# A change to a kernel

A Trainium2 kernel in raw Bass. Each change is traced through the code before it is run; then its result is given, and at the end why.

## The inputs

The reference program's inputs, by name, type and shape:

~~~text
x: float32 [1, 256, 256]
ctx_768: float32 [1, 4096, 192]
mask_1x1xSxS2_bk0: bool [1, 1, 256, 4096]
L0_xattn_ln_gamma: float32 [256]
L0_xattn_ln_beta: float32 [256]
L0_xattn_Wq: float32 [256, 1024]
L0_xattn_Wkv: float32 [192, 2048]
L0_xattn_Wo: float32 [1024, 256]
L0_xattn_bo: float32 [256]
L0_attn_Wqkv_w: float32 [768, 256]
L0_attn_Wqkv_b: float32 [768]
L0_attn_proj: float32 [24, 16]
L0_attn_out_w: float32 [256, 256]
L0_attn_out_b: float32 [256]
L0_ffn_w_q: float32 [2048, 256]
L0_ffn_keys: float32 [8, 64, 2, 128]
L0_ffn_expert_down: float32 [4096, 256]
L0_ffn_expert_up: float32 [4096, 256]
L0_ffn_norm_w: float32 [256]
L1_xattn_Wq: float32 [256, 256]
L1_xattn_bq: float32 [256]
L1_xattn_Wk: float32 [192, 256]
L1_xattn_bk: float32 [256]
L1_xattn_Wv: float32 [192, 256]
L1_xattn_bv: float32 [256]
L1_attn_wq: float32 [256, 256]
L1_attn_bq: float32 [256]
L1_attn_wk: float32 [256, 256]
L1_attn_bk: float32 [256]
L1_attn_wv: float32 [256, 256]
L1_attn_bv: float32 [256]
L1_attn_wo: float32 [256, 256]
L1_attn_bo: float32 [256]
L1_ffn_W_gate_router: float32 [256, 8]
L1_ffn_expert_bias: float32 [8]
L1_ffn_Wg: float32 [8, 256, 192]
L1_ffn_Wu: float32 [8, 256, 192]
L1_ffn_Wd: float32 [8, 192, 256]
L1_ffn_Wg_s: float32 [256, 192]
L1_ffn_Wu_s: float32 [256, 192]
L1_ffn_Wd_s: float32 [192, 256]
~~~

## The kernel

This version passes the check below. Parts that the changes do not touch are left out, as marked.

~~~python
from contextlib import ExitStack
import numpy as np
import concourse.bass as bass
from concourse import mybir
ACT = mybir.ActivationFunctionType
ALU = mybir.AluOpType
AX = mybir.AxisListType
F32 = mybir.dt.float32
BF16 = mybir.dt.bfloat16
U32 = mybir.dt.uint32
I32 = mybir.dt.int32
U8 = mybir.dt.uint8
P = 128
T = 256
TT = T // P
D = 256
DC = D // P
# ... lines 18 to 30 left out
FF, MOE = 192, 8
FALL = (MOE + 1) * FF
FT = (FALL + P - 1) // P
REM = FF - P
MOE_ORDER = (0, 1, 9, 2, 3, 10, 4, 5, 11, 6, 7, 12, 13, 8)
# ... lines 36 to 45 stand in the diff
    def __call__(self, ins):
        self.n += 1
        ins.then_inc(self.sem, 1)
        self.eng.wait_ge(self.sem, self.n)
def build(nc, a, out):
    with ExitStack() as ctx:
        def sb(name, shape, dt=F32):
            return ctx.enter_context(nc.sbuf_tensor(name, shape, dt))
        def sem(name):
            return ctx.enter_context(nc.semaphore(name))
        bank = [ctx.enter_context(nc.psum_tensor(f"bank{i}", [P, 512], F32)) for i in range(8)]
        ident = sb("ident", [P, P])
        turns = sb("turns", [P, XH])
        ones = sb("ones", [P, P])
        x_res = sb("x_res", [P, TT, D])
        xn = sb("xn", [P, TT, D])
        xnT = sb("xnT", [P, DC, T])
# ... lines 63 to 68 left out
        columns = sb("columns", [P, len(COLUMNS) * DC])
        rows = sb("rows", [P, len(ROWS) * D])
        def column(name, c):
            k = COLUMNS.index(name) * DC + c
            return columns[:, k:k + 1]
        def row(name):
            k = ROWS.index(name) * D
            return rows[:, k:k + D].unsqueeze(1).to_broadcast([P, TT, D])
        region_a = sb("region_a", [P, 14336])
        region_g = sb("region_g", [P, 8192])
# ... lines 79 to 82 left out
        o_acc = region_g[:, 0:2048].rearrange("p (m n) -> p m n", m=XP)
        prob = region_g[:, 2048:4096].rearrange("p (b e k) -> p b e k", b=2, e=2)
        mask_w = region_g[:, 6144:8192]
        oT = region_g[:, 2048:4096].rearrange("p (c n) -> p c n", c=8)
# ... lines 87 to 103 left out
        def part(region, at, size):
            return region[:, at:at + size]
# ... lines 106 to 120 left out
        att_flat = part(region_g, 4160, TT * D).rearrange("p (t n) -> p t n", t=TT)
        attT = sb("attT", [P, DC, T])
# ... lines 123 to 157 left out
        q4T = part(region_g, 0, 512).rearrange("p (c n) -> p c n", c=DC)
        qk_a = part(region_g, 512, T)
        qk_b = part(region_g, 768, P)
        p4 = part(region_g, 1024, 2048).rearrange("p (b k) -> p b k", b=2)
        p4T = part(region_g, 3072, 2048).rearrange("p (b k) -> p b k", b=2)
        o4 = part(region_g, 5120, TT * CD).rearrange("p (t d) -> p t d", t=TT)
        o4T_a = part(region_g, 5504, T)
        o4T_b = part(region_g, 5760, T)[0:CD - P + 1]
# ... lines 166 to 169 left out
        nm4_new = sb("nm4_new", [P, TT])
        diff4 = sb("diff4", [P, UNITS])
        alpha4 = sb("alpha4", [P, UNITS])
        sum4 = sb("sum4", [P, UNITS, 2])
# ... lines 174 to 184 stand in the diff
        wu6 = part(region_u, DC * FALL, DC * FALL).rearrange("p (c n) -> p c n", c=DC)
        wd6 = part(region_a, 0, FT * D).rearrange("p (m n) -> p m n", m=FT)
        wr6 = part(region_a, FT * D + FALL, DC * MOE).rearrange("p (c n) -> p c n", c=DC)
        ebias6 = part(region_a, FT * D + FALL + 16, MOE)
        iota6 = part(region_a, FT * D + FALL + 24, MOE)
        silu6 = part(region_g, 4096, 4 * T).rearrange("p (b n) -> p b n", b=4)
        h6 = part(region_g, 512, FT * T).rearrange("p (m n) -> p m n", m=FT)
# ... lines 192 to 217 left out
        x_in, ident_in, columns_in, weights_in, mask_in, small_in, wkv_in, wo_in = (
            sem(n) for n in ("x_in", "ident_in", "columns_in", "weights_in", "mask_in", "small_in", "wkv_in", "wo_in"))
        rows_in, bias_added = sem("rows_in"), sem("bias_added")
        ctx_landed = sem("ctx_landed")
        dve_step = sem("dve_step")
        consts_set = sem("consts_set")
        blocks_seen, blocks_counted, range_set = sem("blocks_seen"), sem("blocks_counted"), sem("range_set")
        xn_ready, xnT_psum, xnT_ready = sem("xn_ready"), sem("xnT_psum"), sem("xnT_ready")
        q_psum, q_ready = sem("q_psum"), sem("q_ready")
        bias_ready, kv_psum, k_ready, v_ready = (
            sem(n) for n in ("bias_ready", "kv_psum", "k_ready", "v_ready"))
        s_ready, nm_blk_ready, nm_ready, diff_ready, prob_ready, alpha_ready = (
            sem(n) for n in ("s_ready", "nm_blk_ready", "nm_ready", "diff_ready", "prob_ready", "alpha_ready"))
        pT_psum, pT_even, pT_odd, o_psum, o_scaled, o_added = (
            sem(n) for n in ("pT_psum", "pT_even", "pT_odd", "o_psum", "o_scaled", "o_added"))
        l_scaled, l_added, run_kept = sem("l_scaled"), sem("l_added"), sem("run_kept")
        l_ready, lT_psum, lT_ready, recip_psum, pick_in = (
            sem(n) for n in ("l_ready", "lT_psum", "lT_ready", "recip_psum", "pick_in"))
        oT_ready, y_psum, x_ready = sem("oT_ready"), sem("y_psum"), sem("x_ready")
        var_ready, root_ready = sem("var_ready"), sem("root_ready")
        stored = sem("stored")
        late_w_in, ctxT_in, ctx_rows_in, masks5_in, moe_in, moe_small_in = (
            sem(n) for n in ("late_w_in", "ctxT_in", "ctx_rows_in", "masks5_in", "moe_in", "moe_small_in"))
        q4_psum, q4_ready, qk4_psum, qk4_ready = (
            sem(n) for n in ("q4_psum", "q4_ready", "qk4_psum", "qk4_ready"))
        s4_psum, nm4_ready, diff4_ready, p4_ready, alpha4_ready, p4T_psum, p4T_ready0, p4T_ready1, o4_psum, o4_added = (
# ... lines 244 to 249 stand in the diff
            sem(n) for n in ("qkv5_psum", "qkv5_ready", "s5_psum", "s5_ready", "p5_ready", "p5T_psum", "p5T_ready",
                             "o5_psum"))
        router_psum, router_exp, up6_psum, silu_ready, h6_ready, down6_psum, expert_added = (
            sem(n) for n in ("router_psum", "router_exp", "up6_psum", "silu_ready", "h6_ready",
                             "down6_psum", "expert_added"))
        up_in = sem("up_in")
        sim_in, experts_in, wsim_psum, wsim_ready, iota_in = (
            sem(n) for n in ("sim_in", "experts_in", "wsim_psum", "wsim_ready", "iota_in"))
        sim_psum, down_psum, gelu_ready, chosen_ready, chosenT_psum = (
            sem(n) for n in ("sim_psum", "down_psum", "gelu_ready", "chosen_ready", "chosenT_psum"))
        hit_ready, hot_ready, mixw_psum, hidden_ready = (
            sem(n) for n in ("hit_ready", "hot_ready", "mixw_psum", "hidden_ready"))
        lin_in, norm_done = sem("lin_in"), sem("norm_done")
        qk2_psum, q2_ready, k2_ready, v2_psum, v2_ready = (
            sem(n) for n in ("qk2_psum", "q2_ready", "k2_ready", "v2_psum", "v2_ready"))
        fq_psum, fk_psum, k_maxed, k_stab_ready, fq_arg, fk_arg, fq_ready, fk_ready = (
            sem(n) for n in ("fq_psum", "fk_psum", "k_maxed", "k_stab_ready", "fq_arg", "fk_arg", "fq_ready", "fk_ready"))
        pvhT_ready, turned_psum = sem("pvhT_ready"), sem("turned_psum")
        s2_psum, s2_ready, p2_ready, p2T_psum, p2T_even, p2T_odd, pv2_psum = (
            sem(n) for n in ("s2_psum", "s2_ready", "p2_ready", "p2T_psum", "p2T_even", "p2T_odd", "pv2_psum"))
        fT_psum, fqT_ready, fkT_ready, mix_psum, mix_ready, hv_psum = (
            sem(n) for n in ("fT_psum", "fqT_ready", "fkT_ready", "mix_psum", "mix_ready", "hv_psum"))
        gap_ready, gap_exp, att_ready, attT_psum, attT_ready = (
            sem(n) for n in ("gap_ready", "gap_exp", "att_ready", "attT_psum", "attT_ready"))
        norms = [0]
        def refine_rstd(dve, step):
            step(nc.vector.reciprocal(rstd[:, :], root[:, :]))
            step(nc.vector.scalar_tensor_tensor(newton[:, :], var[:, :], -0.5, rstd[:, :], ALU.mult, ALU.mult))
            step(nc.vector.tensor_tensor(newton[:, :], newton[:, :], rstd[:, :], ALU.mult))
            step(nc.vector.scalar_tensor_tensor(rstd[:, :], newton[:, :], 1.5, rstd[:, :], ALU.add, ALU.mult))
# ... lines 280 to 282 left out
        def layer_norm(dve, step, src, dst, after):
            for t in range(TT):
                ins = nc.vector.bn_stats(bn[:, t], src(t))
            step(ins)
            for t in range(TT):
                ins = nc.vector.bn_aggr(mv[:, t], bn[:, t])
            step(ins)
            nc.vector.tensor_scalar(var[:, :], mv[:, :, 1], *SCALE_AND_EPS[norms[0]], ALU.mult, ALU.add).then_inc(var_ready, 1)
            norms[0] += 1
            dve.wait_ge(root_ready, norms[0])
            refine_rstd(dve, step)
            for t in range(TT):
                ins = nc.vector.tensor_scalar(dst[:, t], src(t), mv[:, t, 0:1], rstd[:, t:t + 1],
                                              ALU.subtract, ALU.mult)
                ins.then_inc(after, 1)
        def within(b, last):
            return nc.s_assert_within(b, 0, last)
        def kept(t):
            return x_res[:, t]
        def summed(banks):
            return lambda t: bank[banks[t]][:, 0:D]
# ... lines 304 to 306 left out
        def turn_xn(pe, nth, into, spare=0, spare_bank=7):
            for k in range(spare):
                nc.tensor.transpose(bank[spare_bank][:, k % 4 * P:(k % 4 + 1) * P], ident[:, :], ident[:, :])
            for t in range(TT):
                pe.wait_ge(xn_ready, TT * (nth - 1) + t + 1)
                for c in range(DC):
                    mm = nc.tensor.transpose(into[c][:, t * P:(t + 1) * P],
                                             xn[:, t, c * P:(c + 1) * P], ident[:, :])
                    if t == TT - 1:
                        mm.then_inc(xnT_psum, 1)
        def turn_and_project(pe, nth, src, banks, w, into):
            add_residual(into)
            pe.wait_ge(att_ready, nth)
            for c in range(DC):
                for t in range(TT):
                    mm = nc.tensor.transpose(bank[banks[c]][:, t * P:(t + 1) * P], src[:, t, c * P:(c + 1) * P],
                                             ident[:, :])
                mm.then_inc(attT_psum, 1)
            pe.wait_ge(attT_ready, 2 * nth)
            for t in range(TT):
                for c in range(DC):
                    mm = nc.tensor.matmul(bank[into[t]][:, 0:D], lhsT=attT[:, c, t * P:(t + 1) * P], rhs=w[:, c, :],
                                          start=False, stop=c == DC - 1)
            mm.then_inc(y_psum, 1)
# ... lines 331 to 335 left out
        def keep_first(act, nth, banks):
            act.wait_ge(xn_ready, TT * nth - 1)
            nc.scalar.copy(x_res[:, 0], bank[banks[0]][:, 0:D]).then_inc(x_ready, 1)
        def keep_second(banks):
            nc.vector.tensor_copy(x_res[:, 1], bank[banks[1]][:, 0:D]).then_inc(x_ready, 1)
        block = ctx.enter_context(nc.Block())
        @block.sync
        def _(sp):
            sp.dma_start(x_res[:, :, :], a["x"].rearrange("(t p) d -> p t d", p=P)).then_inc(x_in, 16)
            sp.dma_start(ident[:, :], a["ident"]).then_inc(ident_in, 16)
# ... lines 346 to 364 left out
            sp.dma_start(rows[:, :], a["rows"].partition_broadcast(P)).then_inc(rows_in, 16)
# ... lines 366 to 369 left out
            for dst, name in ((wqk2, "wqk2"), (wv2, "wv2"), (wo2, "wo2")):
                sp.dma_start(dst, a[name].rearrange("(c p) n -> p c n", p=P)).then_inc(lin_in, 16)
            for dst, name in ((proj, "proj"), (minus_half, "minus_half"), (mixT, "mixT"), (qk_bias[:, :], "qk_bias")):
                sp.dma_start(dst, a[name]).then_inc(lin_in, 16)
# ... lines 374 to 379 left out
            sp.wait_ge(x_ready, 3)
# ... lines 381 to 393 left out
            for w, name in enumerate(("wq5", "wk5", "wv5", "wo5")):
                sp.dma_start(w5[:, w], a[name].rearrange("(c p) n -> p c n", p=P)).then_inc(late_w_in, 16)
            sp.wait_ge(x_ready, 5)
            sp.dma_start(keep5, a["keep5"].rearrange("p (t n) -> p t n", t=TT)).then_inc(masks5_in, 16)
# ... lines 398 to 406 left out
            for t in range(TT):
                sp.wait_ge(x_ready, 10 + t)
                sp.dma_start(out.rearrange("(t p) d -> p t d", p=P)[:, t], x_res[:, t, :]).then_inc(stored, 16)
            sp.wait_ge(stored, 32)
        @block.tensor
        def _(pe):
# ... lines 413 to 424 left out
            for m in range(8):
                dst = bank[4 + m // 2][:, (m % 2) * T:(m % 2 + 1) * T]
# ... lines 427 to 535 left out
            mm.then_inc(y_psum, 1)
# ... lines 537 to 555 left out
            for t in range(TT):
                dst = bank[0][:, t * D:(t + 1) * D]
# ... lines 558 to 576 left out
            for x2, sq, ready, psum, first in ((q2T, q2sq, q2_ready, fq_psum, 2), (k2T, k2sq, k2_ready, fk_psum, 0)):
# ... lines 578 to 580 left out
                for t in range(TT):
                    for c in range(4):
                        dst = bank[first + t][:, c * P:(c + 1) * P]
# ... lines 584 to 665 left out
            pe.wait_ge(bias_added, 2)
# ... lines 667 to 669 left out
            pe.wait_ge(x_ready, 3)
            for t in range(TT):
                for half in range(2):
                    for c in range(DC):
                        mm = nc.tensor.matmul(bank[2 + 2 * t + half][:, :], lhsT=xnT[:, c, t * P:(t + 1) * P],
# ... lines 675 to 678 left out
            for e in range(ET):
# ... lines 680 to 682 left out
                for c in range(DC):
                    mm = nc.tensor.matmul(bank[(6, 7, 0, 1)[b % 4]][:, (e % 2) * T:(e % 2 + 1) * T],
                                          lhsT=downT[:, c, e * P:(e + 1) * P], rhs=xnT[:, c, :],
# ... lines 686 to 688 left out
                if e == ET - 7:
                    pe.wait_ge(chosen_ready, 3)
                    for k in range(3):
                        mm = nc.tensor.transpose(bank[2][:, k * P:(k + 1) * P], chosen[:, k, :], ident[:, :])
# ... lines 693 to 710 left out
            pe.wait_ge(hidden_ready, 2 + P // GS)
            pe.wait_ge(up_in, 32)
            for t in range(TT):
                for e in range(ET):
# ... lines 715 to 722 stand in the diff
                for c in range(DC):
                    mm = nc.tensor.matmul(bank[2][:, m * T:(m + 1) * T], lhsT=wq4[:, c, m * P:(m + 1) * P],
                                          rhs=xnT[:, c, :], start=c == 0, stop=c == DC - 1)
            mm.then_inc(q4_psum, 1)
# ... lines 727 to 796 left out
            for t in range(TT):
                mm = nc.tensor.transpose(bank[0][:, t * P:(t + 1) * P], o4[:, t, 0:P], ident[:, :])
            mm.then_inc(o4T_psum, 1)
            for t in range(TT):
                mm = nc.tensor.transpose(bank[1][0:CD - P, t * P:(t + 1) * P], o4[:, t, P:CD], ident[:, :])
            mm.then_inc(o4T_psum, 1)
            pe.wait_ge(o4T_ready, 2)
            for t in range(TT):
                nc.tensor.matmul(bank[2 + t][:, 0:D], lhsT=o4T_a[:, t * P:(t + 1) * P], rhs=wv4a,
                                 start=False, stop=False)
# ... lines 807 to 849 stand in the diff
            pe.wait_ge(moe_small_in, 48)
            for t in range(TT):
                for c in range(DC):
                    mm = nc.tensor.matmul(bank[2][:, t * MOE:(t + 1) * MOE], lhsT=xnT[:, c, t * P:(t + 1) * P],
# ... lines 854 to 856 left out
            def gate_and_up(n):
# ... lines 858 to 861 left out
                for w, at in ((wg6, 0), (wu6, T)):
                    for c in range(DC):
                        mm = nc.tensor.matmul(bank[b][0:size, at:at + T], lhsT=w[:, c, m * P:m * P + size],
                                              rhs=xnT[:, c, :], start=c == 0, stop=c == DC - 1)
# ... lines 866 to 882 left out
            def down_shared():
                pe.wait_ge(h6_ready, FT)
                pe.wait_ge(expert_added, 3)
                for t in range(TT):
                    nc.tensor.matmul(bank[ACCS[0][t]][:, 0:D], lhsT=h6[:, MOE, t * P:(t + 1) * P], rhs=wd6[:, MOE, :],
                                     start=True, stop=False)
                    nc.tensor.matmul(bank[ACCS[0][t]][:, 0:D], lhsT=h6[0:REM, FT - 1, t * P:(t + 1) * P],
                                     rhs=wd6[0:REM, FT - 1, :], start=False, stop=True).then_inc(y_psum, 1)
# ... lines 891 to 896 left out
        def _(act):
# ... lines 898 to 900 left out
            for c in range(DC):
                nc.scalar.activation(xnT[:, c, :], bank[c][:, 0:T], ACT.Identity, bias=column("L0_xattn_ln_beta", c),
                                     scale=column("L0_xattn_ln_gamma", c)).then_inc(xnT_ready, 1)
# ... lines 904 to 915 left out
            with act.Fori(0, n_blocks) as i:
# ... lines 917 to 919 left out
                def copy_keys(p):
                    act.wait_ge(kv_psum, base8 + (p + 1))
                    nc.scalar.copy(keys[:, p, :], bank[2 * slot_of("kv", p)][:, :]).then_inc(k_ready, 1)
# ... lines 923 to 958 left out
            nc.scalar.copy(xnT[:, 0, :], bank[0][:, 0:T]).then_inc(xnT_ready, 1)
            for m in range(4):
                act.wait_ge(qk2_psum, 3 + m // 2)
                ins = nc.scalar.activation(k2T[:, m, :], bank[4 + m // 2][:, (m % 2) * T:(m % 2 + 1) * T], ACT.Identity,
                                           bias=qk_bias[:, 4 + m:5 + m], scale=0.5).then_inc(k2_ready, 1)
# ... lines 964 to 969 left out
            def copy_features(nth, first, fT, ready):
                for k in range(2):
                    act.wait_ge(fT_psum, nth + k)
                    nc.scalar.activation(fT[:, 2 * k:2 * k + 2, :],
                                         bank[first + k][:, :].rearrange("p (c n) -> p c n", c=2),
                                         ACT.Identity, bias=qk_bias[:, 8:9]).then_inc(ready, 1)
# ... lines 976 to 983 left out
            def copy_p2T(c, g):
# ... lines 985 to 987 left out
                nc.scalar.copy(p2T[c % 2][:, g, :], bank[0][:, :]).then_inc(p2T_even, 1)
            def copy_values(c):
                act.wait_ge(hv_psum, c + 1)
                nc.scalar.copy(pvhT[:, c], bank[2 + c % 2][:, :].rearrange("p (w n) -> p w n", w=2)
# ... lines 992 to 1012 left out
            act.wait_ge(attT_psum, 1)
            nc.scalar.copy(attT[:, 0, :], bank[0][:, 0:T]).then_inc(attT_ready, 1)
            take_root(act, 3)
            keep_first(act, 3, (2, 3))
            act.wait_ge(xnT_psum, 5)
            nc.scalar.activation(xnT[:, 0, :], bank[0][:, 0:T], ACT.Copy, scale=column("L0_ffn_norm_w", 0)
                                 ).then_inc(xnT_ready, 1)
            for b in range(ET // 2):
                act.wait_ge(down_psum, b + 1)
                nc.scalar.activation(hidden[:, 2 * b:2 * b + 2, :],
# ... lines 1023 to 1031 stand in the diff
                t = u % TT
                act.wait_ge(nm4_ready, u + 1)
                if u >= 2:
                    act.wait_ge(p4T_psum, 2 * (u - 1))
                for half in range(2):
                    nc.scalar.activation(p4[:, u % 2, half * 512:(half + 1) * 512], bank[2 * (u % 2) + half][:, :],
                                         ACT.Exp, bias=shift4[:, t:t + 1], accum_out=sum4[:, u, half:half + 1]
# ... lines 1039 to 1041 left out
            def copy_p4T(u):
# ... lines 1043 to 1045 left out
                nc.scalar.copy(p4T[:, u % 2, 0:512], bank[4][:, :]).then_inc(p4T_ready0, 1)
# ... lines 1047 to 1049 left out
            for i in range(1, UNITS // TT):
                for t in range(TT):
                    exps4(TT * i + t)
                for t in range(TT):
                    copy_p4T(TT * i + t)
# ... lines 1055 to 1075 stand in the diff
            nc.scalar.activation(r6[:, 0, :, 0:MOE], bank[2][:, 0:TT * MOE].rearrange("p (t e) -> p t e", t=TT),
                                 ACT.Exp, scale=-1.0).then_inc(router_exp, 1)
            for n, m in enumerate(MOE_ORDER):
                size = min(P, FALL - m * P)
                act.wait_ge(up6_psum, n + 1)
# ... lines 1081 to 1085 left out
        def _(dve):
# ... lines 1087 to 1094 left out
            def add_bias(name):
                nc.vector.tensor_tensor(x_res[:, :, :], x_res[:, :, :], row(name), ALU.add).then_inc(bias_added, 1)
# ... lines 1097 to 1102 left out
            def find_range():
# ... lines 1104 to 1108 left out
                step(nc.vector.tensor_tensor(ends.rearrange("p (k b) -> p k b", k=2),
                                             counted.unsqueeze(1).to_broadcast([1, 2, NBLK]),
                                             blk_ends[:, :].rearrange("p (k b) -> p k b", k=2), ALU.mult))
                step(nc.vector.tensor_reduce(both, ends.rearrange("p (k b) -> p k b", k=2), AX.X, ALU.min))
                step(nc.vector.tensor_scalar(begin, both[:, 0:1], float(NBLK), float(NBLK - 1), ALU.add, ALU.min))
                step(nc.vector.tensor_tensor(minus_n, begin, both[:, 1:2], ALU.add))
                step(nc.vector.tensor_scalar(rng[:, 3 * NBLK + 4:3 * NBLK + 5], minus_n, -1.0, 1.0, ALU.mult, ALU.max))
# ... lines 1116 to 1128 left out
            def add_sums(p, base8, base16):
                m, nth = p % XP, base8 + (p + 3)
                dve.wait_ge(alpha_ready, base16 + (2 * p + 6))
                nc.vector.tensor_tensor(l_run[:, m], l_run[:, m], alpha[:, m, :, :, 0], ALU.mult).then_inc(l_scaled, 1)
                dve.wait_ge(l_scaled, nth)
                nc.vector.tensor_tensor(l_run[:, m], l_run[:, m], l_blk[:, m], ALU.add).then_inc(l_added, 1)
            def add_values(p, base8):
# ... lines 1136 to 1140 left out
                nc.vector.tensor_tensor(o_acc[:, m, :], o_acc[:, m, :], turned[:, 0:T], ALU.add).then_inc(o_added, 1)
            with dve.Fori(0, n_blocks) as i:
# ... lines 1143 to 1146 left out
                nc.vector.tensor_scalar(bias_h[:, :, :], mask_b[:, :, bass.ds(at, BLK)], -1.0, -MASKED,
                                        ALU.add, ALU.mult).then_inc(bias_ready, 1)
# ... lines 1149 to 1209 left out
            dve.wait_ge(y_psum, 1)
            dve.wait_ge(bias_added, 1)
            for t in range(TT):
                ins = nc.vector.tensor_tensor(x_res[:, t], x_res[:, t], bank[4 + t][:, 0:D], ALU.add)
            ins.then_inc(x_ready, 1)
            dve.wait_ge(x_ready, 1)
# ... lines 1216 to 1222 left out
            nc.vector.tensor_copy(xnT[:, 1, :], bank[1][:, 0:T]).then_inc(xnT_ready, 1)
            for m in range(4):
                dve.wait_ge(qk2_psum, 1 + m // 2)
                nc.vector.tensor_scalar(q2T[:, m, :], bank[2 + m // 2][:, (m % 2) * T:(m % 2 + 1) * T], 0.5,
                                        qk_bias[:, m:m + 1], ALU.mult, ALU.add).then_inc(q2_ready, 1)
            dve.wait_ge(q2_ready, 4)
            nc.vector.tensor_tensor(q2sq, q2T, q2T, ALU.mult).then_inc(q2_ready, 1)
# ... lines 1230 to 1311 left out
            ins.then_inc(att_ready, 1)
            dve.wait_ge(attT_psum, 2)
            nc.vector.tensor_copy(attT[:, 1, :], bank[1][:, 0:T]).then_inc(attT_ready, 1)
            dve.wait_ge(y_psum, 2)
# ... lines 1316 to 1318 left out
            nc.vector.tensor_scalar(xnT[:, 1, :], bank[1][:, 0:T], column("L0_ffn_norm_w", 1), None, ALU.mult
                                    ).then_inc(xnT_ready, 1)
# ... lines 1321 to 1353 left out
            for k in range(2):
                for t in range(TT):
# ... lines 1356 to 1361 left out
                    step(nc.vector.tensor_reduce(side[:, k, t, :], pick, AX.X, ALU.add))
            step(nc.vector.scalar_tensor_tensor(expert, side[:, 0], float(NK), side[:, 1], ALU.mult, ALU.add))
# ... lines 1364 to 1378 left out
            def one_hots(g, n, at):
                def over(k, size):
                    return chosen_h[:, k, bass.ds(at, GS)].unsqueeze(1).to_broadcast([P, size, GS])
# ... lines 1382 to 1384 left out
                for w in range(3):
                    ins = nc.vector.tensor_tensor(hot_hi[:, g, w], hit_hi[:, g], over(2 + w, ET), ALU.mult)
                ins.then_inc(hot_ready, 1)
            def weigh(g, n, at):
                dve.wait_ge(mixw_psum, n + n)
                for t in range(TT):
                    own = hidden[:, :, bass.ds(at + t * P, GS)]
                    ins = nc.vector.tensor_tensor(own, bank[2 + 2 * g + t][:, :].rearrange("p (h s) -> p h s", h=ET),
                                                  own, ALU.mult)
# ... lines 1394 to 1398 left out
                one_hots(1, two + 2, at + GS)
                weigh(0, two + 1, at)
                one_hots(0, two + 3, at + 2 * GS)
                weigh(1, two + 2, at + GS)
# ... lines 1403 to 1408 stand in the diff
            nc.vector.memset(o4T_b[CD - P:CD - P + 1], 1.0).then_inc(ones4_set, 1)
            nc.vector.memset(nm4_run[:, :], 3e38)
            nc.vector.memset(l4[:, :], 0.0)
            step(nc.vector.memset(o4, 0.0))
            dve.wait_ge(xnT_psum, 8)
            nc.vector.tensor_copy(xnT[:, 1, :], bank[1][:, 0:T]).then_inc(xnT_ready, 1)
            dve.wait_ge(q4_psum, 1)
            for m in range(DC):
                nc.vector.tensor_scalar(q4T[:, m, :], bank[2][:, m * T:(m + 1) * T], column("L1_xattn_bq", m), None,
                                        ALU.add).then_inc(q4_ready, 1)
# ... lines 1419 to 1422 left out
            def maxima4(u):
# ... lines 1424 to 1431 left out
                nc.vector.tensor_scalar(shift4[:, t:t + 1], nm4_new[:, t:t + 1], q_bk4[:, t:t + 1], q_bk4[:, t:t + 1],
                                        ALU.subtract, ALU.add).then_inc(nm4_ready, 1)
# ... lines 1434 to 1443 left out
            def add_values4(u):
# ... lines 1445 to 1447 left out
                nc.vector.scalar_tensor_tensor(o4[:, t, :], o4[:, t, :], alpha4[:, u:u + 1], bank[6 + u % 2][:, 0:CD],
                                               ALU.mult, ALU.add).then_inc(o4_added, 1)
            def add_sums4(u):
                t = u % TT
                dve.wait_ge(alpha4_ready, u + 1)
                step(nc.vector.scalar_tensor_tensor(l4[:, t:t + 1], l4[:, t:t + 1], alpha4[:, u:u + 1],
                                                    sum4[:, u, 0:1], ALU.mult, ALU.add))
                step(nc.vector.tensor_tensor(l4[:, t:t + 1], l4[:, t:t + 1], sum4[:, u, 1:2], ALU.add))
# ... lines 1456 to 1468 left out
            step(nc.vector.reciprocal(l4[:, :], l4[:, :]))
            dve.wait_ge(o4_added, UNITS)
            for t in range(TT):
                nc.vector.tensor_scalar(o4[:, t, :], o4[:, t, :], l4[:, t:t + 1], None, ALU.mult).then_inc(o4_normed, 1)
            dve.wait_ge(o4T_psum, 2)
            nc.vector.tensor_copy(o4T_b[0:CD - P], bank[1][0:CD - P, 0:T]).then_inc(o4T_ready, 1)
            dve.wait_ge(y_psum, 4)
            layer_norm(dve, step, summed((2, 3)), xn, after=xn_ready)
# ... lines 1477 to 1508 stand in the diff
            dve.wait_ge(router_exp, 1)
            score, biased, best2, chosen1, weight = (r6[:, k, :, 0:MOE] for k in (0, 1, 2, 3, 5))
            step(nc.vector.tensor_scalar(score, score, 1.0, None, ALU.add))
            step(nc.vector.reciprocal(score, score))
            step(nc.vector.tensor_tensor(biased, score, ebias6.unsqueeze(1).to_broadcast([P, TT, MOE]), ALU.add))
# ... lines 1514 to 1523 left out
            for t in range(TT):
                ins = nc.vector.scalar_tensor_tensor(chosen1[:, t], iota6, best2[:, t, 1:2], chosen1[:, t],
                                                     ALU.is_equal, ALU.add)
            step(ins)
            step(nc.vector.tensor_tensor(chosen1, chosen1, score, ALU.mult))
            step(nc.vector.tensor_reduce(r6_s[:, :], chosen1, AX.X, ALU.add))
            step(nc.vector.tensor_scalar(r6_s[:, :], r6_s[:, :], 1e-20, None, ALU.add))
            step(nc.vector.reciprocal(r6_s[:, :], r6_s[:, :]))
            for t in range(TT):
                ins = nc.vector.tensor_scalar(weight[:, t], chosen1[:, t], r6_s[:, t:t + 1], None, ALU.mult)
            step(ins)
            def gated(n):
# ... lines 1536 to 1538 left out
                nc.vector.tensor_tensor(h6[0:size, m, :], bank[RING[n % 4]][0:size, T:2 * T], silu6[0:size, n % 4, :],
                                        ALU.mult).then_inc(h6_ready, 1)
            def add_pair(j):
                dve.wait_ge(down6_psum, j + 1)
                for t in range(TT):
                    ins = nc.vector.scalar_tensor_tensor(x_res[:, t], bank[ACCS[j % 2][0]][:, t * D:(t + 1) * D],
                                                         weight[:, t, 2 * j:2 * j + 1], x_res[:, t],
                                                         ALU.mult, ALU.add)
                step(ins)
                for t in range(TT):
                    ins = nc.vector.scalar_tensor_tensor(x_res[:, t], bank[ACCS[j % 2][1]][:, t * D:(t + 1) * D],
                                                         weight[:, t, 2 * j + 1:2 * j + 2], x_res[:, t],
                                                         ALU.mult, ALU.add)
                ins.then_inc(expert_added, 1)
                dve.wait_ge(expert_added, j + 1)
            for n in range(FT):
                gated(n)
# ... lines 1556 to 1562 stand in the diff
        def _(pool):
            nc.gpsimd.memset(prob[:, 1], 0.0).then_inc(prob_ready, 2)
            nc.gpsimd.memset(alpha[:, XP - 2:XP], 0.0).then_inc(alpha_ready, 4)
            nc.gpsimd.memset(probT, 0.0).then_inc(pT_even, 2)
            nc.gpsimd.memset(v_blk[:, :, 1024 - 4 * XD:1024], 0.0).then_inc(pT_odd, 2)
# ... lines 1568 to 1570 left out
def by_tile(m):
    return m.astype(np.float32).reshape(TT, P, T).transpose(1, 0, 2).reshape(P, -1)
def heads_then_rests(w):
    return np.concatenate([w[:, :P].reshape(-1, D), w[:, P:].reshape(-1, D)])
def laid_out(i):
    f = {k: np.asarray(v) for k, v in i.items()}
    f["L0_attn_v_b"] = f["L0_attn_Wqkv_b"][2 * D:]
    wqk = np.zeros((D, 2 * LH, 32), np.float32)
    wqk[:, :, :16] = f["L0_attn_Wqkv_w"][:2 * D].T.reshape(D, 2 * LH, 16)
    bqk = np.zeros((2 * LH, 32), np.float32)
    bqk[:, :16] = f["L0_attn_Wqkv_b"][:2 * D].reshape(2 * LH, 16)
    proj, minus_half = np.zeros((4, 32, 4, 32), np.float32), np.zeros((4, 32, 4, 32), np.float32)
# ... lines 1583 to 1585 left out
    query, key = np.arange(T)[:, None], np.arange(T)[None, :]
    window = (key <= query) & (key >= query - 128)
    mixT = ((key <= query) - 0.25 * window).T.astype(np.float32)
    a = {
        "x": f["x"].reshape(T, D),
        "ctxT": np.ascontiguousarray(np.pad(f["ctx_768"][0].T, ((0, 0), (0, BLK)))),
        "mask": np.ascontiguousarray(f["mask_1x1xSxS2_bk0"].reshape(T, S2)).view(np.uint32),
        "columns": np.concatenate([f[n].reshape(-1, P).T for n in COLUMNS], axis=1),
        "rows": np.concatenate([f[n] for n in ROWS]),
        "Wq": f["L0_xattn_Wq"], "Wkv": f["L0_xattn_Wkv"], "Wo": f["L0_xattn_Wo"],
        "wqk2": wqk.reshape(D, -1), "wv2": np.ascontiguousarray(f["L0_attn_Wqkv_w"][2 * D:].T),
        "wo2": np.ascontiguousarray(f["L0_attn_out_w"].T), "qk_bias": np.concatenate([bqk.reshape(8, P), np.where(np.arange(P) % 32 < LM, 1e-4, 0)[None]]).T.astype(np.float32),
        "proj": proj.reshape(P, P),
        "w_q": f["L0_ffn_w_q"], "keysT": np.ascontiguousarray(f["L0_ffn_keys"].transpose(3, 0, 2, 1).reshape(P, -1)),
        "downT": np.ascontiguousarray(f["L0_ffn_expert_down"].T), "up": f["L0_ffn_expert_up"],
# ... lines 1601 to 1607 stand in the diff
        "wd6": heads_then_rests(np.concatenate([f["L1_ffn_Wd"], f["L1_ffn_Wd_s"][None]])),
        "keep5": by_tile(key > query + 1), "fill5": by_tile(np.where(key > query + 1, 0, -1e9)),
        "iota": np.tile(np.arange(P, dtype=np.float32), (P, 1)),
        "minus_half": minus_half.reshape(P, P),
        "band": by_tile(np.where(window, 0, -10000.0)),
        "mixT": np.concatenate([mixT[:P], mixT[P:, P:]], axis=1),
        "ident": np.eye(P, dtype=np.float32),
        "pick_pair": np.stack([np.arange(P)[:, None] % 32 == 2 * (np.arange(P)[:, None] // 32 + 4 * j) + np.arange(P)[None] // XD
                               for j in range(2)], axis=1).astype(np.float32).reshape(P, -1),
        "block_ends": np.stack([np.arange(NBLK) - NBLK, -1 - np.arange(NBLK)]).astype(np.float32).reshape(1, -1),
# ... lines 1618 to 1631 left out
~~~

## The check

Each version is built for the chip and then run in the instruction-level simulator with its race detector on. The run must end, and the outputs must be finite and agree with the reference within bounds. A version can fail by a data race, a semaphore race, a deadlock, NaN or inf, wrong values, a read of memory that it has not written, or a refusal by the build. The simulator fills memory that was never written with NaN and refuses most reads of bytes that still belong to an earlier tile.

## Change 1, to the kernel above

~~~diff
--- before.py
+++ after.py
@@ -36,10 +36,10 @@
 RING = (3, 4, 5, 6)
 ACCS = ((0, 1), (7, 2))
 UNITS = 2 * S2 // 1024
-COLUMNS = ["L0_xattn_ln_gamma", "L0_xattn_ln_beta", "L0_ffn_norm_w", "L1_xattn_bq", "L1_attn_bq", "L1_attn_bk"]
+COLUMNS = ["L0_xattn_ln_gamma", "L0_xattn_ln_beta", "L0_ffn_norm_w", "L1_xattn_bq", "L1_attn_bq", "L1_attn_bk", "L1_attn_bv"]
 EPS, RMS_EPS = 1e-5, 1e-6
 SCALE_AND_EPS = [(1 + EPS, EPS * EPS), (1.0, EPS), (1 + RMS_EPS, EPS * RMS_EPS), (1.0, EPS), (1.0, EPS), (1.0, EPS)]
-ROWS = ["L0_xattn_bo", "L0_attn_v_b", "L0_attn_out_b", "L1_attn_bv", "L1_attn_bo"]
+ROWS = ["L0_xattn_bo", "L0_attn_v_b", "L0_attn_out_b", "L1_attn_bo"]
 class Chain:
     def __init__(self, eng, sem):
         self.eng, self.sem, self.n = eng, sem, 0
@@ -174,11 +174,16 @@
         l4 = sb("l4", [P, TT])
         w5 = wo[:, :, :].rearrange("p c n -> p (c n)").rearrange("p (w c n) -> p w c n", w=4, c=DC)
         q5T = part(region_g, 0, 512).rearrange("p (c n) -> p c n", c=DC)
-        k5T = part(region_g, 512, 512).rearrange("p (c n) -> p c n", c=DC)
+        wqk5 = sb("wqk5", [P, DC, D])
+        wvo5 = sb("wvo5", [P, DC, D])
+        bq_rep = sb("bq_rep", [P, DC, P])
+        bv_rep = sb("bv_rep", [P, DC, P])
+        fold_cols = sb("fold_cols", [P, 2 * DC])
+        r5 = sb("r5", [P, TT])
         v5 = part(region_g, 1024, 512).rearrange("p (t n) -> p t n", t=TT)
         s5 = part(region_g, 1536, 512).rearrange("p (t n) -> p t n", t=TT)
         p5 = part(region_g, 2048, 512).rearrange("p (t n) -> p t n", t=TT)
-        p5T = part(region_g, 2560, 512)
+        p5T = part(region_g, 2560, 512).rearrange("p (t k) -> p t k", t=TT)
         keep5 = part(region_g, 6016, 512).rearrange("p (t n) -> p t n", t=TT)
         fill5 = part(region_g, 6528, 512).rearrange("p (t n) -> p t n", t=TT)
         wg6 = part(region_u, 0, DC * FALL).rearrange("p (c n) -> p c n", c=DC)
@@ -244,6 +249,8 @@
             sem(n) for n in ("s4_psum", "nm4_ready", "diff4_ready", "p4_ready", "alpha4_ready", "p4T_psum",
                              "p4T_ready0", "p4T_ready1", "o4_psum", "o4_added"))
         v5_ready = sem("v5_ready")
+        reps_set, folded5_psum, folded5_ready, r5_ready = (
+            sem(n) for n in ("reps_set", "folded5_psum", "folded5_ready", "r5_ready"))
         o4_normed, o4T_psum, o4T_ready, ones4_set = (
             sem(n) for n in ("o4_normed", "o4T_psum", "o4T_ready", "ones4_set"))
         qkv5_psum, qkv5_ready, s5_psum, s5_ready, p5_ready, p5T_psum, p5T_ready, o5_psum = (
@@ -715,8 +722,15 @@
                     mm = nc.tensor.matmul(bank[6 + t][:, 0:D], lhsT=hidden[:, e, t * P:(t + 1) * P],
                                           rhs=up[:, e, :], start=False, stop=e == ET - 1)
             mm.then_inc(y_psum, 1)
-            turn_xn(pe, 4, (bank[0], bank[1]), spare=26, spare_bank=5)
             pe.wait_ge(late_w_in, 128)
+            for k, (left, right) in enumerate(((2, 3), (0, 1))):
+                for c in range(DC):
+                    for h in range(DC):
+                        mm = nc.tensor.matmul(bank[2 + k][:, c * D:(c + 1) * D], lhsT=w5[:, left, h, c * P:(c + 1) * P],
+                                              rhs=w5[:, right, h, :], start=h == 0, stop=h == DC - 1)
+                mm.then_inc(folded5_psum, 1)
+            turn_xn(pe, 4, (bank[0], bank[1]), spare=4, spare_bank=5)
+            pe.wait_ge(folded5_ready, 2)
             pe.wait_ge(xnT_ready, 8)
             pe.wait_ge(x_ready, 5)
             for m in range(DC):
@@ -807,43 +821,59 @@
                 mm = nc.tensor.matmul(bank[2 + t][:, 0:D], lhsT=o4T_b[:, t * P:(t + 1) * P], rhs=wv4b,
                                       start=False, stop=True)
             mm.then_inc(y_psum, 1)
-            turn_xn(pe, 5, (bank[0], bank[1]), spare=26)
+            pe.wait_ge(reps_set, 1)
+            for k, (left, name) in enumerate(((0, "L1_attn_bk"), (1, "L1_attn_bq"))):
+                for c in range(DC):
+                    for h in range(DC):
+                        nc.tensor.matmul(bank[4][:, 2 * k + c:2 * k + c + 1], lhsT=w5[:, left, h, c * P:(c + 1) * P],
+                                         rhs=column(name, h), start=h == 0, stop=h == DC - 1)
+            for h in range(DC):
+                mm = nc.tensor.matmul(bank[5][:, 0:D], lhsT=bv_rep[:, h, :], rhs=w5[:, 3, h, :],
+                                      start=h == 0, stop=h == DC - 1)
+            mm.then_inc(folded5_psum, 1)
+            turn_xn(pe, 5, (bank[0], bank[1]), spare=4)
             pe.wait_ge(xnT_ready, 10)
             pe.wait_ge(x_ready, 7)
-            for w in range(2):
-                for m in range(DC):
-                    for c in range(DC):
-                        mm = nc.tensor.matmul(bank[3 + w][:, m * T:(m + 1) * T], lhsT=w5[:, w, c, m * P:(m + 1) * P],
-                                              rhs=xnT[:, c, :], start=c == 0, stop=c == DC - 1)
-                mm.then_inc(qkv5_psum, 1)
-            for t in range(TT):
-                dst = bank[5][:, t * D:(t + 1) * D]
+            for m in range(DC):
                 for c in range(DC):
-                    mm = nc.tensor.matmul(dst, lhsT=xnT[:, c, t * P:(t + 1) * P], rhs=w5[:, 2, c, :],
+                    mm = nc.tensor.matmul(bank[3][:, m * T:(m + 1) * T], lhsT=wqk5[:, c, m * P:(m + 1) * P],
+                                          rhs=xnT[:, c, :], start=c == 0, stop=c == DC - 1)
+            mm.then_inc(qkv5_psum, 1)
+            pe.wait_ge(folded5_ready, 3)
+            for t in range(TT):
+                for c in range(DC):
+                    nc.tensor.matmul(bank[4][:, 4 + t:5 + t], lhsT=xnT[:, c, t * P:(t + 1) * P],
+                                     rhs=fold_cols[:, c:c + 1], start=c == 0, stop=False)
+                for h in range(DC):
+                    mm = nc.tensor.matmul(bank[4][:, 4 + t:5 + t], lhsT=bq_rep[:, h, :], rhs=column("L1_attn_bk", h),
+                                          start=False, stop=h == DC - 1)
+            mm.then_inc(qkv5_psum, 1)
+            pe.wait_ge(qkv5_ready, 2)
+            for t in range(TT):
+                for c in range(DC):
+                    mm = nc.tensor.matmul(bank[6 + t][:, 0:T], lhsT=q5T[:, c, t * P:(t + 1) * P], rhs=xnT[:, c, :],
+                                          start=c == 0, stop=c == DC - 1)
+                mm.then_inc(s5_psum, 1)
+            for t in range(TT):
+                dst = bank[2][:, t * D:(t + 1) * D]
+                for c in range(DC):
+                    mm = nc.tensor.matmul(dst, lhsT=xnT[:, c, t * P:(t + 1) * P], rhs=wvo5[:, c, :],
                                           start=c == 0, stop=c == DC - 1)
             mm.then_inc(qkv5_psum, 1)
-            pe.wait_ge(qkv5_ready, 4)
-            for t in range(TT):
-                for c in range(DC):
-                    mm = nc.tensor.matmul(bank[6 + t][:, 0:T], lhsT=q5T[:, c, t * P:(t + 1) * P], rhs=k5T[:, c, :],
-                                          start=c == 0, stop=c == DC - 1)
-                mm.then_inc(s5_psum, 1)
+            for k in range(6):
+                nc.tensor.transpose(bank[3][:, k % 4 * P:(k % 4 + 1) * P], ident[:, :], ident[:, :])
             for t in range(TT):
                 pe.wait_ge(p5_ready, t + 1)
                 for j in range(TT):
-                    mm = nc.tensor.transpose(bank[0][:, (2 * t + j) * P:(2 * t + j + 1) * P], p5[:, t, j * P:(j + 1) * P],
-                                             ident[:, :])
-            mm.then_inc(p5T_psum, 1)
-            pe.wait_ge(p5T_ready, 1)
+                    mm = nc.tensor.transpose(bank[t][:, j * P:(j + 1) * P], p5[:, t, j * P:(j + 1) * P], ident[:, :])
+                mm.then_inc(p5T_psum, 1)
             pe.wait_ge(v5_ready, 1)
             for t in range(TT):
+                pe.wait_ge(p5T_ready, t + 1)
                 for j in range(TT):
-                    mm = nc.tensor.matmul(bank[1][:, t * D:(t + 1) * D],
-                                          lhsT=p5T[:, (2 * t + j) * P:(2 * t + j + 1) * P], rhs=v5[:, j, :],
+                    mm = nc.tensor.matmul(bank[4 + 2 * t][:, 0:D], lhsT=p5T[:, t, j * P:(j + 1) * P], rhs=v5[:, j, :],
                                           start=j == 0, stop=j == TT - 1)
-            mm.then_inc(o5_psum, 1)
-            pe.wait_ge(bias_added, 3)
-            turn_and_project(pe, 2, att_flat, (2, 3), w5[:, 3], (4, 5))
+                mm.then_inc(o5_psum, 1)
             turn_xn(pe, 6, (bank[0], bank[1]), spare=26)
             pe.wait_ge(xnT_ready, 12)
             pe.wait_ge(x_ready, 9)
@@ -1023,9 +1053,13 @@
                                      bank[(6, 7, 0, 1)[b % 4]][:, :].rearrange("p (e t) -> p e t", e=2), ACT.Gelu
                                      ).then_inc(gelu_ready, 1)
             take_root(act, 4)
+            act.wait_ge(folded5_psum, 1)
+            nc.scalar.copy(wvo5[:, :, :], bank[2][:, :].rearrange("p (c n) -> p c n", c=DC)).then_inc(folded5_ready, 1)
             keep_first(act, 4, (6, 7))
             act.wait_ge(xnT_psum, 7)
             nc.scalar.copy(xnT[:, 0, :], bank[0][:, 0:T]).then_inc(xnT_ready, 1)
+            act.wait_ge(folded5_psum, 2)
+            nc.scalar.copy(wqk5[:, :, :], bank[3][:, :].rearrange("p (c n) -> p c n", c=DC)).then_inc(folded5_ready, 1)
             act.wait_ge(qk4_psum, 1)
             nc.scalar.copy(qk_a, bank[3][:, 0:T]).then_inc(qk4_ready, 1)
             def exps4(u):
@@ -1055,21 +1089,18 @@
             act.wait_ge(o4T_psum, 1)
             nc.scalar.copy(o4T_a, bank[0][:, 0:T]).then_inc(o4T_ready, 1)
             take_root(act, 5)
+            act.wait_ge(folded5_psum, 3)
+            nc.scalar.copy(fold_cols[:, :], bank[4][:, 0:2 * DC]).then_inc(folded5_ready, 1)
             keep_first(act, 5, (2, 3))
             act.wait_ge(xnT_psum, 9)
             nc.scalar.copy(xnT[:, 0, :], bank[0][:, 0:T]).then_inc(xnT_ready, 1)
-            act.wait_ge(qkv5_psum, 2)
-            for m in range(DC):
-                nc.scalar.activation(k5T[:, m, :], bank[4][:, m * T:(m + 1) * T], ACT.Identity,
-                                     bias=column("L1_attn_bk", m)).then_inc(qkv5_ready, 1)
             for t in range(TT):
                 act.wait_ge(s5_ready, t + 1)
                 nc.scalar.activation(p5[:, t, :], s5[:, t, :], ACT.Exp, scale=-1.0, bias=nm4_new[:, t:t + 1],
                                      accum_out=l4[:, t:t + 1]).then_inc(p5_ready, 1)
-            act.wait_ge(attT_psum, 3)
-            nc.scalar.copy(attT[:, 0, :], bank[2][:, 0:T]).then_inc(attT_ready, 1)
+            act.wait_ge(p5T_psum, 2)
+            nc.scalar.copy(p5T[:, 1], bank[1][:, 0:T]).then_inc(p5T_ready, 1)
             take_root(act, 6)
-            keep_first(act, 6, (4, 5))
             act.wait_ge(xnT_psum, 11)
             nc.scalar.copy(xnT[:, 0, :], bank[0][:, 0:T]).then_inc(xnT_ready, 1)
             act.wait_ge(router_psum, 1)
@@ -1403,6 +1434,10 @@
             one_hots(1, P // GS, P - GS)
             weigh(0, P // GS - 1, P - 2 * GS)
             weigh(1, P // GS, P - GS)
+            for h in range(DC):
+                nc.vector.tensor_copy(bq_rep[:, h, :], column("L1_attn_bq", h).to_broadcast([P, P]))
+                ins = nc.vector.tensor_copy(bv_rep[:, h, :], column("L1_attn_bv", h).to_broadcast([P, P]))
+            ins.then_inc(reps_set, 1)
             dve.wait_ge(y_psum, 3)
             layer_norm(dve, step, summed((6, 7)), xn, after=xn_ready)
             keep_second((6, 7))
@@ -1477,32 +1512,37 @@
             keep_second((2, 3))
             dve.wait_ge(xnT_psum, 10)
             nc.vector.tensor_copy(xnT[:, 1, :], bank[1][:, 0:T]).then_inc(xnT_ready, 1)
+            dve.wait_ge(folded5_ready, 3)
             dve.wait_ge(qkv5_psum, 1)
             for m in range(DC):
-                nc.vector.tensor_scalar(q5T[:, m, :], bank[3][:, m * T:(m + 1) * T], column("L1_attn_bq", m),
+                nc.vector.tensor_scalar(q5T[:, m, :], bank[3][:, m * T:(m + 1) * T], fold_cols[:, DC + m:DC + m + 1],
                                         D ** -0.5, ALU.add, ALU.mult).then_inc(qkv5_ready, 1)
-            dve.wait_ge(qkv5_psum, 3)
-            nc.vector.tensor_tensor(v5, bank[5][:, :].rearrange("p (t n) -> p t n", t=TT), row("L1_attn_bv"), ALU.add
-                                    ).then_inc(v5_ready, 1)
+            dve.wait_ge(qkv5_psum, 2)
+            nc.vector.tensor_scalar(r5[:, :], bank[4][:, 4:4 + TT], D ** -0.5, None, ALU.mult).then_inc(r5_ready, 1)
+            dve.wait_ge(r5_ready, 1)
             dve.wait_ge(masks5_in, 32)
             for t in range(TT):
                 dve.wait_ge(s5_psum, t + 1)
-                step(nc.vector.tensor_tensor(s5[:, t], bank[6 + t][:, 0:T], keep5[:, t], ALU.mult))
+                step(nc.vector.scalar_tensor_tensor(s5[:, t], bank[6 + t][:, 0:T], r5[:, t:t + 1], keep5[:, t],
+                                                    ALU.add, ALU.mult))
                 nc.vector.tensor_tensor_reduce(s5[:, t], s5[:, t], fill5[:, t], -1.0, 3e38, ALU.add, ALU.min,
                                                accum_out=nm4_new[:, t:t + 1]).then_inc(s5_ready, 1)
+            dve.wait_ge(qkv5_psum, 3)
+            nc.vector.tensor_copy(v5, bank[2][:, :].rearrange("p (t n) -> p t n", t=TT)).then_inc(v5_ready, 1)
             dve.wait_ge(p5T_psum, 1)
-            nc.vector.tensor_copy(p5T, bank[0][:, :]).then_inc(p5T_ready, 1)
+            nc.vector.tensor_copy(p5T[:, 0], bank[0][:, 0:T]).then_inc(p5T_ready, 1)
+            bo = rows[:, ROWS.index("L1_attn_bo") * D:(ROWS.index("L1_attn_bo") + 1) * D]
+            step(nc.vector.tensor_tensor(bo, bo, bank[5][:, 0:D], ALU.add))
             add_bias("L1_attn_bo")
+            dve.wait_ge(p5_ready, TT)
             step(nc.vector.reciprocal(l4[:, :], l4[:, :]))
-            dve.wait_ge(o5_psum, 1)
-            for t in range(TT):
-                ins = nc.vector.tensor_scalar(att_flat[:, t], bank[1][:, t * D:(t + 1) * D], l4[:, t:t + 1], None, ALU.mult)
-            ins.then_inc(att_ready, 1)
-            dve.wait_ge(attT_psum, 4)
-            nc.vector.tensor_copy(attT[:, 1, :], bank[3][:, 0:T]).then_inc(attT_ready, 1)
-            dve.wait_ge(y_psum, 5)
-            layer_norm(dve, step, summed((4, 5)), xn, after=xn_ready)
-            keep_second((4, 5))
+            dve.wait_ge(bias_added, 3)
+            for t in range(TT):
+                dve.wait_ge(o5_psum, t + 1)
+                nc.vector.scalar_tensor_tensor(x_res[:, t], bank[4 + 2 * t][:, 0:D], l4[:, t:t + 1], x_res[:, t],
+                                               ALU.mult, ALU.add).then_inc(x_ready, 1)
+            dve.wait_ge(x_ready, 9)
+            layer_norm(dve, step, kept, xn, after=xn_ready)
             dve.wait_ge(moe_small_in, 48)
             dve.wait_ge(xnT_psum, 12)
             nc.vector.tensor_copy(xnT[:, 1, :], bank[1][:, 0:T]).then_inc(xnT_ready, 1)
@@ -1556,7 +1596,7 @@
                 if n in (3, 6, 9, 13):
                     add_pair((3, 6, 9, 13).index(n))
             for t in range(TT):
-                dve.wait_ge(y_psum, 6 + t)
+                dve.wait_ge(y_psum, 5 + t)
                 nc.vector.tensor_tensor(x_res[:, t], x_res[:, t], bank[ACCS[0][t]][:, 0:D], ALU.add
                                         ).then_inc(x_ready, 1)
         @block.gpsimd
@@ -1601,7 +1641,7 @@
         "ctx": f["ctx_768"][0], "wq4": f["L1_xattn_Wq"],
         "wk4T": np.concatenate([f["L1_xattn_Wk"].T, f["L1_xattn_bk"][:, None]], axis=1),
         "wv4": np.concatenate([f["L1_xattn_Wv"], f["L1_xattn_bv"][None]], axis=0),
-        "wq5": f["L1_attn_wq"], "wk5": f["L1_attn_wk"], "wv5": f["L1_attn_wv"], "wo5": f["L1_attn_wo"],
+        **{f"w{n}5": np.ascontiguousarray(f[f"L1_attn_w{n}"].T) for n in "qkv"}, "wo5": f["L1_attn_wo"],
         "wr6": f["L1_ffn_W_gate_router"], "ebias6": f["L1_ffn_expert_bias"],
         "wg6": np.ascontiguousarray(heads_then_rests(np.concatenate([f["L1_ffn_Wg"], f["L1_ffn_Wg_s"][None]]).transpose(0, 2, 1)).T),
         "wu6": np.ascontiguousarray(heads_then_rests(np.concatenate([f["L1_ffn_Wu"], f["L1_ffn_Wu_s"][None]]).transpose(0, 2, 1)).T),
~~~

### Trace

1. The hunks, in order.
- COLUMNS gains "L1_attn_bv"; ROWS loses it.
- k5T goes. wqk5 and wvo5 [P,2,256], bq_rep and bv_rep [P,2,128], fold_cols [P,4] and r5 [P,2] are added. p5T is split by t.
- New semaphores: reps_set, folded5_psum, folded5_ready, r5_ready.
- PE, before turn 4: weight products go into banks 2 and 3, with two folded5_psum increments.
- PE, layer 5: bias products go into banks 4 and 5; one q product (bank 3), r (bank 4, columns 4 and 5), scores (6, 7), v (2), p5 transposes (0, 1), o5 (4, 6). The projection is gone.
- ACT: copies of wvo5, wqk5, fold_cols and p5T[:, 1]; keep_first(6) is gone.
- DVE: replicas, r5, the new score op, v5 copy, p5T[:, 0], the row sum, and x_res written directly.
- The final y_psum wait becomes `5 + t`. The host transposes wq, wk and wv.

2. Is the algebra right? With the host transpose, `lhsT=w5[:, left, h, c * P:(c + 1) * P]` holds W^T rows h. For (2,3) bank 2 gets Wv·Wo, and for (0,1) bank 3 gets Wq·Wk^T. The layer-5 product `lhsT=wqk5[:, c, m * P:(m + 1) * P]` gives Wk·Wq^T·x. Scores against xnT give x·Wq·Wk^T·y. The remaining terms are Wk·bq in fold_cols 2 and 3 (read as `DC + m`), Wq·bk in columns 0 and 1, and bq·bk through bq_rep. r5 is scaled by D^-0.5, as q5T is. bv·Wo joins the bo row, which is valid because the normalised probabilities sum to 1. The values agree.

3. Do accumulation groups in bank 4 clear each other? Each column runs h=0 with start, then h=1, before the next column starts. The Trainium skill's PSUM page says `first_mm` clears bits over the bank, not data, so finished columns keep their values. Columns 4 and 5 are sequential too: two c products, two h products, then the next t. No group is open while another starts.

4. Are banks 2 and 3 free at the first fold? `pe.wait_ge(hidden_ready, 2 + P // GS)` precedes the up products, after the weighing that reads banks 2 to 5. ACT reads bank 2 and then bank 3 after folded5_psum 1 and 2. PE rewrites them only after `pe.wait_ge(folded5_ready, 2)`. All three folded5_ready increments are ACT's, so its counts are unambiguous.

5. Can the moved `late_w_in, 128` wait hang? The printed w5 loads come before `sp.wait_ge(x_ready, 5)` and after x_ready 3. x_ready 4 and 5 now follow the fold, because ACT waits for folded5_psum 1 before keep_first(4). Lines 381 to 393 are left out, but no printed wait there needs x_ready 4. ACT's `take_root(act, 4)` depends on y_psum 3, which PE incremented before the fold.

6. Layer-5 fold. reps_set comes from the last DVE replica, on a FIFO engine. PE reads `columns` only after it, and DVE has used columns long before. Banks 4 and 5 held the p4T transposes; the deciding PE waits lie in left-out lines. ACT copies columns 0:4 after folded5_psum 3, and PE writes columns 4 and 5 only after `pe.wait_ge(folded5_ready, 3)`. DVE waits for the same 3 before fold_cols and before bank 5, which closes both reads.

7. Layer-5 counts. qkv5_psum goes 1 (q), 2 (r), 3 (v). qkv5_ready reaches 2 from DVE alone. Bank 3 receives spare transposes after qkv5_ready 2, so the q reads are over. Bank 2 receives v after `pe.wait_ge(x_ready, 7)`, which covers both keeps of banks 2 and 3. o5 writes bank 4 after `v5_ready`, which follows r5 on DVE, and bank 6 after s5's first read. No bank conflict appears.

8. p5T handoff. PE's transposes give p5T_psum 1 for bank 0 and 2 for bank 1. DVE waits for 1, then `nc.vector.tensor_copy(p5T[:, 0], bank[0][:, 0:T]).then_inc(p5T_ready, 1)`. ACT waits for 2, then `nc.scalar.copy(p5T[:, 1], bank[1][:, 0:T]).then_inc(p5T_ready, 1)`. PE does `pe.wait_ge(p5T_ready, t + 1)`, then reads `p5T[:, t, ...]`. Can the first increment be ACT's?

9. For t=0 PE needs DVE's copy, but value 1 is met by either engine. ACT's path: p5_ready 2, PE's second pair of transposes, p5T_psum 2, its copy. DVE's path after s5_ready 2: wait for qkv5_psum 3, copy v5 (512 columns from PSUM), wait for p5T_psum 1, copy p5T[:, 0]. No line makes ACT wait for DVE's p5T copy. PE's `v5_ready` wait orders the v5 copy, which is one instruction earlier, but not DVE's p5T copy.

10. Does PE's program order settle it? p5T_psum 1 precedes 2, but that orders the starts, not the finishes on two engines; the architecture page of the Trainium skill says engines run in parallel and synchronise only through semaphores. So DVE may be late in v5 while ACT posts value 1, and PE would load p5T[:, 0] too early. For t=1 the value 2 needs both increments and is sound. The older two-engine handoffs differ: xnT_ready is awaited at the full count 8 or 10, `o4T_ready` at 2, and p4T has p4T_ready0 and p4T_ready1. The new wait at 1 is met by different increments.

11. The remainder. `dve.wait_ge(p5_ready, TT)` covers l4's accumulators. x_res is written after bias_added 3; x_ready 8 and 9 are both DVE's, and the wait for 9 is consistent. The final y_psum counts are 5 and 6, since only four precede them. The removed PE wait for bias_added 3 has moved to DVE. turn 6's spare in bank 7 follows the s5 read through p5_ready 2.

12. Operands. The new score op takes one PSUM tensor (bank 6 or 7), an SBUF scalar and keep5; the x_res update takes one PSUM tensor. The net SBUF growth is 2048+2048+1024+1024+16+8+8−1024 = 5152 bytes per partition; the total cannot be formed because allocations are left out.

13. Weighing. The one fault found is p5T_ready: two unordered increments from DVE and ACT, and a wait for 1 that either can meet. A wrong p5T[:, 0] read would follow only on some schedules, while the ambiguous wait exists on every one, so a semaphore race is the expected first report. A data race on p5T[:, 0] is the alternative label for the same defect.

Verdict before the run: it fails with a semaphore race (chance of passing: 6 in 100).

### Result

The version failed with a semaphore race.

~~~text
SemaphoreRace: PE (I-2003) waits for semaphore $186 p5T_ready >= 1, which can be met by DVE (I-4013) (incremented it to 1) and also by Activation (I-2725) (incremented it to 2): on hardware the wait may pass after either.
~~~

## Trying a fix

Steps 8 to 10 found it. PE's I-2003 is the t = 0 wait for `p5T_ready` >= 1, semaphore $186; DVE's I-4013 copies `p5T[:, 0]` and Activation's I-2725 copies `p5T[:, 1]`. The two halves need counts that belong to one engine each.

~~~diff
--- before.py
+++ after.py
@@ -868,7 +868,6 @@
                     mm = nc.tensor.transpose(bank[t][:, j * P:(j + 1) * P], p5[:, t, j * P:(j + 1) * P], ident[:, :])
                 mm.then_inc(p5T_psum, 1)
-            pe.wait_ge(v5_ready, 1)
-            for t in range(TT):
-                pe.wait_ge(p5T_ready, t + 1)
+            for t in range(TT):
+                pe.wait_ge((v5_ready, p5T_ready)[t], 2 - t)
                 for j in range(TT):
                     mm = nc.tensor.matmul(bank[4 + 2 * t][:, 0:D], lhsT=p5T[:, t, j * P:(j + 1) * P], rhs=v5[:, j, :],
@@ -1531,5 +1530,5 @@
             nc.vector.tensor_copy(v5, bank[2][:, :].rearrange("p (t n) -> p t n", t=TT)).then_inc(v5_ready, 1)
             dve.wait_ge(p5T_psum, 1)
-            nc.vector.tensor_copy(p5T[:, 0], bank[0][:, 0:T]).then_inc(p5T_ready, 1)
+            nc.vector.tensor_copy(p5T[:, 0], bank[0][:, 0:T]).then_inc(v5_ready, 1)
             bo = rows[:, ROWS.index("L1_attn_bo") * D:(ROWS.index("L1_attn_bo") + 1) * D]
             step(nc.vector.tensor_tensor(bo, bo, bank[5][:, 0:D], ALU.add))
~~~

DVE alone now raises `v5_ready`, to 1 for v5 and to 2 for `p5T[:, 0]`; PE waits for 2 at t = 0. ACT alone raises `p5T_ready`, and PE waits for its 1 at t = 1. No semaphore is added and neither copy waits for these counts, so no cycle arises. The remaining risk is a later fault that the stopped run hid, in left-out lines or in the folded values. Chance of passing: 85 in 100.

The patched version passed the check.

The run confirms that both waits now pass and the check found no second fault behind the first; it shows nothing of timing, and the patched version was not run on a chip. The patch cures the fault: DVE's 2 on `v5_ready` and ACT's 1 on `p5T_ready` each have one producer. PE waits for no more work than the change meant, so no overlap is given up. `v5_ready` now also stands for `p5T[:, 0]`. No other printed place needs mending.

## Why change 1 failed

An engine may wait for less than the full count of a semaphore that two engines increment where each increment that the wait does not count is ordered after the wait, or after the increments that it counts. Here ACT's increment was ordered after neither, and the message names both increments as able to meet the wait; the overview page of the Trainium skill says engines run in parallel and synchronise only through semaphores. Before the change one copy by DVE filled all of p5T and made the only increment, so a wait for 1 had one meaning.

A result on a chip could be wrong: if ACT posts first, PE may load p5T[:, 0] before DVE has written it (not run).

The trace in hindsight. The forecast was right, by the real cause: steps 8 to 10 found it and step 13 ranked it first. Step 5 is false for x_ready 4: DVE's `keep_second((6, 7))` also increments x_ready and does not wait for the fold, so only 5 must follow the fold; the step's conclusion does not change, since it finds no printed wait there for x_ready 4. In step 10, "orders the starts" is too strong: p5T_psum orders only when each copy may start, and DVE may still be in its v5 copy when ACT's copy starts. Steps 5 and 6 left the load waits and the p4T readers of banks 4 and 5 to unprinted lines; the patched version keeps those lines of the change, so the check found nothing there. Step 13's alternative label of a data race is settled by the message.

To carry over. When a copy formerly done by one engine is split over two, check each wait below the full count on their shared semaphore: it is sound where each increment that the wait does not count is ordered after the wait or after the increments that it counts; where that is not so, give each engine its own semaphore or wait for the full count.
